# A change to a kernel

A Trainium2 kernel in raw Bass. Each change is traced through the code before it is run; then its result is given, and at the end why.

## The inputs

From the reference program:

~~~python
kernel_name = 'mk_gnn_preln_d2_gnn_r16_4a58ac'
~~~

The reference program's inputs, by name, type and shape:

~~~text
x: float32 [5000, 64]
src: int32 [165000]
dst: int32 [165000]
edge_attr_64: float32 [165000, 64]
edge_weight: float32 [165000]
L0_gnn_encW: float32 [64, 64]
L0_gnn_encb: float32 [64]
L0_gnn_eencW: float32 [64, 64]
L0_gnn_eencb: float32 [64]
L0_gnn_convW1: float32 [4, 64, 128]
L0_gnn_convb1: float32 [4, 128]
L0_gnn_convLnG: float32 [4, 128]
L0_gnn_convLnB: float32 [4, 128]
L0_gnn_convW2: float32 [4, 128, 64]
L0_gnn_convb2: float32 [4, 64]
L0_gnn_t: float32 [4]
L0_gnn_normG: float32 [4, 64]
L0_gnn_normB: float32 [4, 64]
L0_gnn_linW: float32 [64, 64]
L0_gnn_linb: float32 [64]
~~~

## The kernel

This version passes the check below. Parts that the changes do not touch are left out, as marked.

~~~python
from contextlib import ExitStack
import concourse.bass as bass
from concourse import mybir
F32 = mybir.dt.float32
BF16 = mybir.dt.bfloat16
I32 = mybir.dt.int32
ALU = mybir.AluOpType
ACT = mybir.ActivationFunctionType
AX_X = mybir.AxisListType.X
P = 128
N, D, E, L = 5000, 64, 165000, 4
D2 = 2 * D
NT = N // 125
NPAD = P * NT
K = 12
W = P * K
NW = 54
HALF = NW * W
EPAD = 2 * HALF
GT = 4
NG = K // GT
GC = GT * P
B_REAL = E - HALF - (NW - 1) * W
# ... lines 24 to 30 stand in the diff
EPS = 1e-7
LN_EPS = 1e-5
NC_CHUNK = 5
CT = NT // NC_CHUNK
MC = 10
MT = NT // MC
ACCS = 5
ZCOLS = EPAD * D // (P * NW * L)
TRASH = NPAD
XT = 5
ROWS = EPAD // W
ROWS_REAL = E // W
assert B_PARTS * K == B_REAL and NPAD == 5120 and CPART * CTILE == FLAT and ZCOLS * P * NW * L == EPAD * D
class Chain:
    def __init__(self, eng, sem, base=0):
        self.eng, self.sem, self.base, self.n = eng, sem, base, 0
    def __call__(self, ins):
        self.n += 1
        ins.then_inc(self.sem, 1)
        self.eng.wait_ge(self.sem, self.base + self.n)
def gnn(nc, x, src, dst, edge_attr, edge_weight, encW, encb, eencW, eencb, W1, b1, lnG, lnB, W2, b2,
        t, normG, normB, linW, linb, out):
    def dram(name, shape, dt=F32):
        return nc.dram_tensor(name, shape, dt).ap()
    src_flat = dram("src_flat", [EPAD])
# ... lines 56 to 62 stand in the diff
    acc = [dram(f"acc{i}", [NPAD + P, D]) for i in range(ACCS)]
    ZROW = EPAD
    with ExitStack() as whole:
        def sb(name, shape, dt=F32, ctx=whole):
            return ctx.enter_context(nc.sbuf_tensor(name, shape, dt))[tuple([slice(None)] * len(shape))]
        def sem(name):
            return whole.enter_context(nc.semaphore(name))
        ident = sb("ident", [P, P])
        ones = sb("ones", [P, P])
        attrW = sb("attrW", [P, P])
        attrB = sb("attrB", [P, 1])
        last_idx = sb("last_idx", [P, NT], I32)
        first_idx = sb("first_idx", [P, NT], I32)
        win_hot = sb("win_hot", [P, NW])
        patch_i = sb("patch_i", [P, 3], I32)
        cpen = sb("cpen", [1, 1])
        x_acc = sb("x_acc", [P, NT, D])
        h_cur = sb("h_cur", [P, NT, D])
        W1s = sb("W1s", [D + 1, L, D2])
        W2s = sb("W2s", [D2, L, D])
        lnGs = sb("lnGs", [D2, L])
        lnBs = sb("lnBs", [D2, L])
        ln_eps = sb("ln_eps", [P, 1])
        b2s = sb("b2s", [P, L, D])
        nGs = sb("nGs", [P, L, D])
        nBs = sb("nBs", [P, L, D])
        ts = sb("ts", [P, L])
        linWs = sb("linWs", [D, D])
        linbs = sb("linbs", [P, D])
        stats = sb("stats", [P, 3, NT])
        zeros = sb("zeros", [P, ZCOLS])
        zl = whole.enter_context(nc.psum_tensor("zl", [P, W], F32))[:, :]
        rx = whole.enter_context(nc.psum_tensor("rx", [P, W], F32))[:, :]
        turn = whole.enter_context(nc.psum_tensor("turn", [P, 1024], F32))[:, :]
        ps = [bank[:, i * 512:(i + 1) * 512] for bank, count in ((zl, 3), (rx, 3), (turn, 2)) for i in range(count)]
# ... lines 98 to 111 stand in the diff
            cnt_i = sb("cnt_i", [P, NT], I32, c)
            cnt_r = sb("cnt_r", [P, NT], F32, c)
            before = sb("before", [P, NT], F32, c)
            has = sb("has", [P, NT], F32, c)
            rows = sb("rows", [P, NT, CTILE], F32, c)
            b_first_i = sb("b_first_i", [P, 1], I32, c)
            b_first = sb("b_first", [P, 1], F32, c)
            b_cnt = sb("b_cnt", [P, 2], F32, c)
            b_spot = sb("b_spot", [P, 2], F32, c)
            b_last = sb("b_last", [P, 2], F32, c)
            win_i = sb("win_i", [P, NW], I32, c)
            win_f = sb("win_f", [P, NW], F32, c)
            win_le = sb("win_le", [P, NW], F32, c)
            pen_end = sb("pen_end", [1, 16], BF16, c)
            cpen_b = sb("cpen_b", [1, 1], BF16, c)
            zero = sb("zero", [P, (NT + 1) * D], F32, c)
# ... lines 128 to 170 stand in the diff
                    sp.wait_ge(out_pen, 32)
                    sp.dma_start(cpen_b[:, :], run_pen[HALF:HALF + 1].unsqueeze(0)).then_inc(in_cpen, 16)
# ... lines 173 to 206 stand in the diff
                                    ALU.subtract).then_inc(norm_g, 1)
                    g.wait_ge(norm_v, 3)
                    g.wait_ge(norm_a, 1)
# ... lines 210 to 220 stand in the diff
                    with nc.allow_non_contiguous_dma("columns of parameters, once"):
                        a.dma_start(attrB[0:D, :], eencb.unsqueeze(1)).then_inc(in_par, 16)
                        a.dma_start(attrB[D:D2, :], eencb.unsqueeze(1)).then_inc(in_par, 16)
                        a.dma_start(lnGs[:, :], lnG.rearrange("l d -> d l")).then_inc(in_par, 16)
                        a.dma_start(lnBs[:, :], lnB.rearrange("l d -> d l")).then_inc(in_par, 16)
                    a.dma_start(W1s[0:D, :, :], W1.rearrange("l k m -> k l m")).then_inc(in_par, 16)
                    a.dma_start(W1s[D:D + 1, :, :], b1.unsqueeze(0)).then_inc(in_par, 16)
                    a.dma_start(W2s[:, :, :], W2.rearrange("l k m -> k l m")).then_inc(in_par, 16)
                    a.dma_start(b2s.rearrange("p l d -> p (l d)"),
                                b2.rearrange("l d -> (l d)").partition_broadcast(P)).then_inc(in_par, 16)
                    for dest, v in ((nGs, normG), (nBs, normB)):
                        a.dma_start(dest[:, 0:L - 1, :].rearrange("p l d -> p (l d)"),
                                    v[1:L, :].rearrange("l d -> (l d)").partition_broadcast(P)).then_inc(in_par, 16)
                        a.dma_start(dest[:, L - 1, :], v[0, :].partition_broadcast(P)).then_inc(in_par, 16)
# ... lines 235 to 345 stand in the diff
                    link(v.scalar_tensor_tensor(out=b_spot[:, 1:2], in0=b_spot[:, 0:1], scalar=-float(NT),
                                                in1=b_first[:, 0:1], op0=ALU.mult, op1=ALU.add))
                    v.tensor_copy(patch_i[:, 2:3], b_spot[:, 1:2])
                    v.tensor_scalar(b_last[:, 0:1], ps[0][:, 0:1], -1.0, None, ALU.add)
                    link(v.tensor_scalar(b_last[:, 1:2], ps[0][:, 0:1], -1.0 - W, None, ALU.add))
                    v.tensor_copy(patch_i[:, 0:1], b_last[:, 0:1])
                    v.tensor_copy(patch_i[:, 1:2], b_first[:, 0:1])
                    v.tensor_scalar(win_le[:, :], win_f[:, :], b_last[:, 0:1], None, ALU.is_le)
                    link(v.tensor_scalar(win_hot[:, :], win_f[:, :], b_last[:, 1:2], None, ALU.is_gt))
# ... lines 355 to 369 stand in the diff
                                                op0=ALU.add, op1=ALU.mult))
                    link(v.scalar_tensor_tensor(out=before[:, :], in0=before[:, :], scalar=float(EPAD), in1=node[:, :],
                                                op0=ALU.add, op1=ALU.add))
                    link(v.tensor_copy(first_idx[:, :], before[:, :]))
                    link(v.scalar_tensor_tensor(out=cnt_t[:, :], in0=cnt_r[:, :], scalar=-1.0 - ZROW, in1=has[:, :],
                                                op0=ALU.add, op1=ALU.mult))
                    link(v.tensor_scalar(cnt_t[:, :], cnt_t[:, :], float(ZROW), None, ALU.add))
                    link(v.tensor_copy(last_idx[:, :], cnt_t[:, :]))
        with ExitStack() as c:
            xg = [sb(f"xg{i}", [P, K, 2, D], F32, c) for i in range(2)]
            ea = [sb(f"ea{i}", [P, 2, K, D], F32, c) for i in range(2)]
            at = sb("at", [P, NG, GC], F32, c)
            idx = [sb(f"idx{i}", [P, 2, K], I32, c) for i in range(2)]
# ... lines 383 to 389 left out
            st_all = sb("st_all", [P, 2, 2, K, D2], F32, c)
# ... lines 391 to 398 left out
            lncur = sb("lncur", [D2, 2], F32, c)
            W1c = sb("W1c", [D + 1, D2], F32, c)
            W2c = sb("W2c", [D2, D], F32, c)
            prow = sb("prow", [1, 4, D2], F32, c)
# ... lines 403 to 413 left out
            y = sb("y", [P, MT, D2], F32, c)
            sqjunk = sb("sqjunk", [P, MT, D2], BF16, c)
# ... lines 416 to 427 left out
            pads_ok, in_lists, list_step, lists_ok, out_lists = (
                sem(n) for n in ("pads_ok", "in_lists", "list_step", "lists_ok", "out_lists"))
            xg_in = [[sem(f"xg_in{i}_{gr}") for gr in range(NG)] for i in range(2)]
            ea_in, idx_in, rp_in, st_out = (
                [sem(f"{n}{i}") for i in range(2)] for n in ("ea_in", "idx_in", "rp_in", "st_out"))
            z_ps, u_ok, l_ok, diff_ok, ex_ok, max_ok, sums_ok, back_ps, back_sb = (
                sem(n) for n in ("z_ps", "u_ok", "l_ok", "diff_ok", "ex_ok", "max_ok", "sums_ok", "back_ps", "back_sb"))
            dve_step, node_step, centre_step, den_ok, tcur_ok, gather_go = (
                sem(n) for n in ("dve_step", "node_step", "centre_step", "den_ok", "tcur_ok", "gather_go"))
            carry_ok, prow_ps, pold_in, pdiff_ok, pexp_ok, pnew_ok, patched = (
                sem(n) for n in ("carry_ok", "prow_ps", "pold_in", "pdiff_ok", "pexp_ok", "pnew_ok", "patched"))
            dn_in = [sem(f"dn_in{i}") for i in range(MC)]
            hin_ok, hinT_ps, hinT_sb, y_ps, ysum_ok, yroot_ok, y_ok, yT_ps, zT_sb, o_ps = (
                sem(n) for n in ("hin_ok", "hinT_ps", "hinT_sb", "y_ps", "ysum_ok", "yroot_ok", "y_ok", "yT_ps", "zT_sb",
                                 "o_ps"))
            x_ok, xsum_ok, xroot_ok, ha_ok, h_ok, tab_out = (
                sem(n) for n in ("x_ok", "xsum_ok", "xroot_ok", "ha_ok", "h_ok", "tab_out"))
            at_ps, at_sb, heads_zero, load_go = sem("at_ps"), sem("at_sb"), sem("heads_zero"), sem("load_go")
# ... lines 446 to 448 left out
            with nc.Block() as block:
                @block.sync
                def _(sp):
# ... lines 452 to 454 left out
                    def load(g, w, b, parts=P):
# ... lines 456 to 465 left out
                        for h in range(2):
                            sp.dma_start(rp[b][h * D:(h + 1) * D, :], run_pen[bass.ds(h * HALF + w * W, W + 1)]
                                         .partition_broadcast(D)).then_inc(rp_in[b], 16)
                    sums_v = sums[0:EPAD, :].rearrange("(h w p k) c -> h w p (k c)", h=2, w=NW, p=P)
# ... lines 470 to 474 left out
                    head_pieces = run_head[0:EPAD, :].rearrange("(g p i) d -> g p (i d)", g=L * NW, p=P)
                    def clear(g):
                        sp.dma_start(head_pieces[g], zeros[:, :]).then_inc(heads_zero, 16)
                    def store_nodes(k):
                        sp.dma_start(h_tab.rearrange("(p t) d -> p t d", t=NT)[:, k * MT:(k + 1) * MT, :],
                                     h_cur[:, k * MT:(k + 1) * MT, :]).then_inc(tab_out, 16)
# ... lines 481 to 488 left out
                    with sp.Fori(0, L) as l:
# ... lines 490 to 503 left out
                        sp.dma_start(pold.rearrange("p a d -> p (a d)"), sums[bass.ds(last, 1), :]).then_inc(pold_in, 16)
                        sp.dma_start(hrow[:, :], h_tab[bass.ds(split, 1), :]).then_inc(pold_in, 16)
                        sp.wait_ge(pnew_ok, l + 1)
                        sp.dma_start(h_tab[bass.ds(split, 1), :], hnew[:, :]).then_inc(patched, 16)
                        sp.wait_ge(patched, 32 * l + 16)
                        sp.dma_start(h_cur[:, bass.ds(split_t, 1), :], h_tab.rearrange("(p t) d -> p t d", t=NT)
                                     [:, bass.ds(split_t, 1), :]).then_inc(patched, 16)
                        for b in range(2):
                            load((l + 1) * NW + b, b, b)
                        for k in range(MC):
                            sp.wait_ge(h_ok, MC * l + k + 1)
# ... lines 515 to 520 stand in the diff
                        sp.wait_ge(ea_in[b], 32 * (PAIRS * L + 1))
                        sp.wait_ge(rp_in[b], 32 * (PAIRS * L + 1))
                @block.gpsimd
                def _(g_):
                    def window(g, i, l, b):
                        g_.wait_ge(idx_in[b], 32 * (l * PAIRS + i + 1))
                        g_.sem_inc(gather_go, 1)
                        for k in range(K):
                            if k % GT == 0:
                                g_.wait_ge(z_ps, NG * g + k // GT + 1 - NG * 2 + Z0)
                                g_.sem_inc(gather_go, 1)
                            for h in range(2):
                                g_.indirect_dma_start(xg[b][:, k, h, :], None, h_tab[:, :], bass.IndirectOffsetOnAxis(
                                    ap=idx[b][:, h, k:k + 1], axis=0)).then_inc(xg_in[b][k // GT], 16)
                    with g_.Fori(0, L) as l:
# ... lines 536 to 543 left out
                        for t_ in range(NT):
                            g_.indirect_dma_start(dn[:, t_, :], None, sums[:, :], bass.IndirectOffsetOnAxis(
                                ap=last_idx[:, t_:t_ + 1], axis=0)).then_inc(dn_in[t_ // MT], 16)
                @block.tensor
                def _(pe):
                    pe.sem_inc(z_ps, Z0)
                    pe.sem_inc(back_ps, BP0)
                    def forward(g, i, l, b):
                        pe.wait_ge(ea_in[b], 32 * (l * PAIRS + i + 1))
                        for gr in range(NG):
# ... lines 554 to 556 left out
                            for j in range(GT):
                                for h in range(2):
                                    ins = pe.matmul(ps[6 + (b + gr) % 2][h * D:(h + 1) * D, j * P:(j + 1) * P],
                                                    ea[b][:, h, gr * GT + j, :], ident[:, :], start=True, stop=True)
                            ins.then_inc(at_ps, 1)
                        pe.wait_ge(diff_ok, g + D0)
                        for gr in range(NG):
                            pe.wait_ge(at_sb, NG * g + gr + 1 + A0)
                            pe.matmul(ps[gr][:, :], attrW[:, :], at[:, gr, :], start=True, stop=True)
                            pe.wait_ge(xg_in[b][gr], 32 * GT * (l * PAIRS + i + 1))
# ... lines 567 to 584 left out
                    with pe.Fori(0, L) as l:
# ... lines 586 to 603 left out
                        base = MC * l
                        for k in range(MC + 1):
                            if k < MC:
                                pe.wait_ge(hin_ok, base + k + 1)
# ... lines 608 to 612 left out
                            if k:
                                pe.wait_ge(y_ok, base + k)
# ... lines 615 to 617 left out
                            if k < MC:
                                pe.wait_ge(hinT_sb, base + k + 1)
# ... lines 620 to 623 left out
                            if k:
                                pe.wait_ge(zT_sb, base + k)
                                if k > 1:
                                    pe.wait_ge(x_ok, base + k - 1)
# ... lines 628 to 632 left out
                def _(a):
                    a.wait_ge(pads_ok, 2)
                    whole_rows = ROWS_REAL * W
                    for dest, lst in ((src_i, src), (wgt_n, edge_weight)):
                        for r0, r1 in ((0, 96), (96, ROWS_REAL)):
                            a.dma_start(dest[r0:r1, :], lst[r0 * W:r1 * W].rearrange("(r i) -> r i", i=W)).then_inc(in_lists, 16)
                        a.dma_start(dest[ROWS_REAL:ROWS, 0:E - whole_rows], lst[whole_rows:E].unsqueeze(0)).then_inc(in_lists, 16)
# ... lines 640 to 645 left out
                    def logits(g, i, l, b):
                        for gr in range(NG):
                            a.wait_ge(z_ps, NG * (g - 1) + gr + 1 + Z0)
                            a.wait_ge(at_ps, NG * g + gr + 1)
                            a.activation(at[:, gr, :], ps[6 + (b + gr) % 2][:, :], ACT.Copy).then_inc(at_sb, 1)
# ... lines 651 to 670 left out
                    def exponentials(g):
                        a.wait_ge(diff_ok, g + 1 + D0)
                        a.activation(step[:, :], step[:, :], ACT.Exp, scale=-1.0)
                        a.activation(rx[:, :], rx[:, :], ACT.Exp, scale=-1.0).then_inc(ex_ok, 1)
                    with a.Fori(0, L) as l:
# ... lines 676 to 691 left out
                        a.activation(pdiff[:, :, :], pdiff[:, :, :], ACT.Exp, scale=-1.0).then_inc(pexp_ok, 1)
                        base = MC * l
                        for k in range(MC + 3):
                            if k < MC:
                                a.wait_ge(hinT_ps, base + k + 1)
                                a.activation(hinT[0:D, :], ps[0][0:D, :], ACT.Copy).then_inc(hinT_sb, 1)
                            if 0 < k <= MC:
                                a.wait_ge(yT_ps, base + k)
                                if k > 1:
                                    a.wait_ge(o_ps, base + k - 1)
                                a.activation(zT[:, :], ps[3][:, :], ACT.Relu, scale=lncur[:, 0:1], bias=lncur[:, 1:2]
                                             ).then_inc(zT_sb, 1)
                            if k < MC:
                                a.wait_ge(y_ps, base + k + 1)
                                for j in range(MT):
                                    ins = a.activation(sqjunk[:, j, :], ps[6 + k % 2][:, j * P:(j + 1) * P], ACT.Square,
                                                       accum_out=yroot[:, k % 2, j:j + 1])
                                ins.then_inc(ysum_ok, 1)
                                a.wait_ge(ysum_ok, base + k + 1)
                                a.activation(yroot[:, k % 2, :], yroot[:, k % 2, :], ACT.Sqrt, scale=1.0 / D2, bias=ln_eps[:, 0:1]
                                             ).then_inc(yroot_ok, 1)
                            if 1 < k < MC + 2:
                                a.wait_ge(x_ok, base + k - 1)
                                for j in range(MT):
                                    ins = a.activation(sqjunk[:, j, 0:D], x_acc[:, (k - 2) * MT + j, :], ACT.Square,
                                                       accum_out=xroot[:, k % 2, j:j + 1])
                                ins.then_inc(xsum_ok, 1)
                                a.wait_ge(xsum_ok, base + k - 1)
                                a.activation(xroot[:, k % 2, :], xroot[:, k % 2, :], ACT.Sqrt, scale=1.0 / D, bias=ln_eps[:, 0:1]
                                             ).then_inc(xroot_ok, 1)
                            if k > 2:
                                cs = slice((k - 3) * MT, (k - 2) * MT)
                                a.wait_ge(ha_ok, base + k - 2 + 1)
                                a.activation(h_cur[:, cs, :], h_cur[:, cs, :], ACT.Relu).then_inc(h_ok, 1)
                @block.vector
                def _(v):
# ... lines 728 to 732 left out
                    def window(g, w, i, l, b):
# ... lines 734 to 741 left out
                        v.tensor_tensor(rx[:, :], segmax[:, :], zl[:, :], ALU.subtract).then_inc(diff_ok, 1)
# ... lines 743 to 747 left out
                        v.tensor_tensor_scan(den[b][:, :], keep[b][:, :], rx[:, :], start2[:, 0:1],
                                             ALU.mult, ALU.add).then_inc(den_ok, 1)
                        link(v.scalar_tensor_tensor(out=rx[:, :], in0=u[b][:, :], scalar=EPS, in1=rx[:, :],
                                                    op0=ALU.add, op1=ALU.mult))
                        v.tensor_tensor_scan(num[b][:, :], keep[b][:, :], rx[:, :], start2[:, 1:2],
                                             ALU.mult, ALU.add).then_inc(sums_ok, 1)
# ... lines 754 to 793 left out
                    with v.Fori(0, L) as l:
# ... lines 795 to 807 left out
                        v.tensor_scalar(tcur[:, 1:2], tcur[:, 0:1], EPS, None, ALU.mult).then_inc(tcur_ok, 1)
# ... lines 809 to 819 left out
                        v.tensor_tensor(pdiff[:, 1, :], pmax[:, :], prow[:, 3, D:D2], ALU.subtract).then_inc(pdiff_ok, 1)
# ... lines 821 to 830 left out
                        base = MC * l
                        for k in range(MC + 3):
                            if k < MC:
                                cs = slice(k * MT, (k + 1) * MT)
                                v.wait_ge(dn_in[k], 16 * MT * (l + 1))
                                if k > 1:
                                    v.wait_ge(hinT_ps, base + k - 1)
                                agg = hin[:, k % 2, :, :]
                                link(v.reciprocal(agg, dn[:, cs, 0:D]))
                                v.tensor_tensor(agg, dn[:, cs, D:D2], agg, ALU.mult).then_inc(hin_ok, 1)
                            if 1 < k < MC + 2:
                                cs = slice((k - 2) * MT, (k - 1) * MT)
                                v.wait_ge(o_ps, base + k - 1)
                                v.tensor_tensor(x_acc[:, cs, :], x_acc[:, cs, :], ps[2][:, 0:MT * D].rearrange("p (t d) -> p t d", d=D),
                                                ALU.add).then_inc(x_ok, 1)
                            if 0 < k <= MC:
                                v.wait_ge(yroot_ok, base + k)
                                if k > 1:
                                    v.wait_ge(yT_ps, base + k - 1)
                                link(v.reciprocal(yinv[:, :], yroot[:, (k - 1) % 2, :]))
                                v.tensor_tensor(y[:, :, :], ps[6 + (k - 1) % 2].rearrange("p (t d) -> p t d", d=D2),
                                                yinv.unsqueeze(2).broadcast_to([P, MT, D2]), ALU.mult).then_inc(y_ok, 1)
                            if k > 2:
                                cs = slice((k - 3) * MT, (k - 2) * MT)
                                v.wait_ge(xroot_ok, base + k - 2)
# ... lines 856 to 865 left out
        with ExitStack() as c:
            TW = 2 * K
            TB = 8
            NB = NG
            ST = TW - XT
            SIZES = [min(TB, ST - TB * q) for q in range(NB)]
# ... lines 872 to 887 left out
            row_i = sb("row_i", [P, P], I32, c)
# ... lines 889 to 900 left out
            tabs = [x_acc, h_cur]
# ... lines 902 to 919 left out
            with nc.Block() as block:
# ... lines 921 to 971 left out
                def _(g_):
# ... lines 973 to 976 left out
                    g_.affine_select(out=tri[:, :], in_=tri[:, :], compare_op=ALU.is_gt, fill=0.0, base=0,
                                     pattern=[[-1, P]], channel_multiplier=1).then_inc(ftri, 1)
# ... lines 979 to 1097 left out
                def _(a):
                    a.sem_inc(v_sb, V0)
                    a.sem_inc(gh_sb, GS0)
                    for k in range(MC + 1):
# ... lines 1102 to 1106 left out
                        if k:
                            a.wait_ge(fc_ok, k)
                            for j in range(MT):
                                ins = a.activation(squares[:, j, :], h_cur[:, (k - 1) * MT + j, :], ACT.Square,
                                                   accum_out=froot[:, (k - 1) % 2, j:j + 1])
# ... lines 1112 to 1119 left out
                    def rows(w, b):
# ... lines 1121 to 1148 left out
                def _(v):
# ... lines 1150 to 1196 left out
                    def compare(w, i, b, q, link):
# ... lines 1198 to 1200 left out
                        tiles = [(n, (q * TB + n) // 2, (q * TB + n) % 2) for n in range(SIZES[q])]
# ... lines 1202 to 1221 left out
                    def hots(w, i, b, link):
# ... lines 1223 to 1288 left out
~~~

## The check

Each version is built for the chip and then run in the instruction-level simulator with its race detector on. The run must end, and the outputs must be finite and agree with the reference within bounds. A version can fail by a data race, a semaphore race, a deadlock, NaN or inf, wrong values, a read of memory that it has not written, or a refusal by the build. The simulator fills memory that was never written with NaN and refuses most reads of bytes that still belong to an earlier tile.

## Change 1, to the kernel above

~~~diff
--- before.py
+++ after.py
@@ -24,7 +24,7 @@
 B_PARTS = B_REAL // K
 FLAT = EPAD // P
 FLAT_REAL = E - (P - 1) * FLAT
-CTILE = 108
+CTILE = 432
 CPART = FLAT // CTILE
 TILES = P * CPART
 BIG = float(2.0 ** 126)
@@ -56,7 +56,6 @@
     src_tile, wgt_tile, lo_tile, hi_tile = (dram(f"{n}_tile", [EPAD]) for n in ("src", "wgt", "lo", "hi"))
     dst_tab = dram("dst_tab", [TILES + 1, CTILE])
     run_pen = dram("run_pen", [EPAD + 16], BF16)
-    cnt_tab = dram("cnt_tab", [NPAD])
     h_tab = dram("h_tab", [NPAD, D])
     sums = dram("sums", [EPAD + P, D2])
     run_head = dram("run_head", [EPAD + NPAD, D])
@@ -98,14 +97,22 @@
         with ExitStack() as c:
             dflat_i = sb("dflat_i", [P, FLAT], I32, c)
             dflat = sb("dflat", [P, FLAT], F32, c)
-            dprev = sb("dprev", [P, FLAT], F32, c)
+            same = sb("same", [P, FLAT], F32, c)
             pen = sb("pen", [P, FLAT], BF16, c)
             padrow = sb("padrow", [1, CTILE], F32, c)
-            tdiag = sb("tdiag", [P, CPART, P], F32, c)
-            tlast_b = sb("tlast_b", [P, TILES], F32, c)
-            junk = sb("junk", [P, TILES], F32, c)
-            signs = sb("signs", [P, TILES], BF16, c)
-            node_h = sb("node_h", [P, NT], F32, c)
+            down = sb("down", [P, P], F32, c)
+            row_i = sb("node_row_i", [P, P + 1], I32, c)
+            row_t_i = sb("node_col_i", [P, NT], I32, c)
+            row40 = sb("row40", [P, P + 1], F32, c)
+            row_t = sb("row_t", [P, NT], F32, c)
+            upto = sb("upto", [P, CPART, P + 1], F32, c)
+            beyond = sb("beyond", [P, CPART, P], F32, c)
+            equal = sb("equal", [P, CPART, P], F32, c)
+            rest = sb("rest", [P, CPART], F32, c)
+            upto_n = sb("upto_n", [P, CPART], F32, c)
+            steps = sb("steps", [P, CPART, NT], F32, c)
+            end1 = sb("end1", [P, 1], F32, c)
+            junk = sb("junk", [P, CTILE], F32, c)
             node_i = sb("node_i", [P, NT], I32, c)
             node = sb("node", [P, NT], F32, c)
             cnt_t = sb("cnt_t", [P, NT], F32, c)
@@ -128,43 +135,35 @@
             encWs = sb("encWs", [D, D], F32, c)
             encbs = sb("encbs", [P, D], F32, c)
             xn = sb("xn", [P, NT, D], F32, c)
-            xnT = sb("xnT", [D, 2, 512], F32, c)
+            xnT = sb("xnT", [D, 2, 2, 512], F32, c)
             cleared, pool_made, id_made = sem("cleared"), sem("pool_made"), sem("id_made")
-            in_dst, in_par, in_x, in_enc, in_bfirst = (
-                sem(f"in_{n}") for n in ("dst", "par", "x", "enc", "bfirst"))
-            in_prev, tdiag_ok, in_cnt, in_cpen = (sem(n) for n in ("in_prev", "tdiag_ok", "in_cnt", "in_cpen"))
-            assert TILES == 3 * 512
-            out_tabs, out_dst, out_pen, out_cnt = (
-                sem(f"out_{n}") for n in ("tabs", "dst", "pen", "cnt"))
-            dst_f, pen_f, tlast_ps, bcnt_ok, bcnt_ps, tiles_ok, cnt_ok = (
-                sem(f"has_{n}") for n in ("dstf", "penf", "tlastps", "bcnt", "bcntps", "tiles", "cnt"))
-            tlast_sb, xnT_ps, xnT_sb, enc_ps, enc_sb = (
-                sem(f"has_{n}") for n in ("tlastsb", "xnTps", "xnTsb", "encps", "encsb"))
+            in_dst, in_par, in_x, in_enc, in_bfirst, in_cpen = (
+                sem(f"in_{n}") for n in ("dst", "par", "x", "enc", "bfirst", "cpen"))
+            out_tabs, out_dst, out_pen, out_h = (
+                sem(f"out_{n}") for n in ("tabs", "dst", "pen", "h"))
+            dst_f, pen_f, bcnt_ok, bcnt_ps, tiles_ok, cnt_ok = (
+                sem(f"has_{n}") for n in ("dstf", "penf", "bcnt", "bcntps", "tiles", "cnt"))
+            hots_ok, tiles_ps, end1_ok, prev_ps, before_ps = (
+                sem(f"has_{n}") for n in ("hots", "tilesps", "end1", "prevps", "beforeps"))
+            xnT_ps, xnT_sb, enc_ps, enc_sb = (
+                sem(f"has_{n}") for n in ("xnTps", "xnTsb", "encps", "encsb"))
             g_cleared, norm_v, norm_a, norm_g = (sem(n) for n in ("g_cleared", "norm_v", "norm_a", "norm_g"))
-            RG = 2
+            RG = 5
             in_rows = [sem(f"in_rows{i}") for i in range(RG)]
             set_step = sem("set_step")
-            node_ok, signs_ok = sem("node_ok"), sem("signs_ok")
-            N_CLEAR = 5
-            SIGNED = range(17, NT)
+            N_CLEAR = 7
             with nc.Block() as block:
                 @block.sync
                 def _(sp):
                     real = (P - 1) * FLAT
                     sp.wait_ge(cleared, 1)
-                    sp.dma_start(dflat_i[0:P - 1, :], dst[0:real].rearrange("(p i) -> p i", i=FLAT)).then_inc(in_dst, 16)
+                    for p0, p1 in ((0, 112), (112, P - 1)):
+                        sp.dma_start(dflat_i[p0:p1, :], dst[p0 * FLAT:p1 * FLAT].rearrange("(p i) -> p i", i=FLAT)
+                                     ).then_inc(in_dst, 16)
                     sp.dma_start(dflat_i[P - 1:P, 0:FLAT_REAL], dst[real:E].unsqueeze(0)).then_inc(in_dst, 16)
-                    sp.wait_ge(g_cleared, 1)
-                    sp.dma_start(h_cur[0:N // NT, :, :].rearrange("p t d -> p (t d)"),
-                                 x.rearrange("(p t) d -> p (t d)", t=NT)).then_inc(in_x, 16)
-                    sp.dma_start(encWs[:, :], encW).then_inc(in_enc, 16)
-                    sp.dma_start(encbs[:, :], encb.partition_broadcast(P)).then_inc(in_enc, 16)
-                    sp.wait_ge(cleared, N_CLEAR)
-                    sp.wait_ge(g_cleared, 3)
-                    sp.dma_start(sums[ZROW:ZROW + P, 0:D], ones[:, 0:D]).then_inc(out_tabs, 16)
-                    sp.dma_start(sums[ZROW:ZROW + P, D:D2], zero[:, 0:D]).then_inc(out_tabs, 16)
-                    for a in acc:
-                        sp.dma_start(a.rearrange("(p t) d -> p (t d)", p=P), zero[:, :]).then_inc(out_tabs, 16)
+                    sp.wait_ge(dst_f, 1)
+                    sp.dma_start(dst_tab[0:TILES, :].rearrange("(p j) e -> p (j e)", p=P), dflat[:, :]).then_inc(out_dst, 16)
+                    sp.dma_start(dst_tab[TILES:TILES + 1, :], padrow[:, :]).then_inc(out_dst, 16)
                     sp.wait_ge(pen_f, 1)
                     sp.dma_start(run_pen[0:EPAD].rearrange("(p i) -> p i", i=FLAT), pen[:, :]).then_inc(out_pen, 16)
                     sp.dma_start(run_pen[EPAD:EPAD + 16].unsqueeze(0), pen_end[:, :]).then_inc(out_pen, 16)
@@ -173,34 +172,27 @@
                     for k in range(NC_CHUNK):
                         sp.wait_ge(enc_sb, k + 1)
                         sp.dma_start(h_tab.rearrange("(p t) d -> p t d", t=NT)[:, k * CT:(k + 1) * CT, :],
-                                     h_cur[:, k * CT:(k + 1) * CT, :]).then_inc(out_tabs, 16)
-                    sp.wait_ge(cnt_ok, 1)
-                    sp.dma_start(cnt_tab.rearrange("(p t) -> p t", t=NT), cnt_r[:, :]).then_inc(out_cnt, 16)
-                    sp.wait_ge(out_cnt, 16)
-                    sp.dma_start(before[0:1, 1:NT], cnt_tab[0:NT - 1].unsqueeze(0)).then_inc(in_cnt, 16)
-                    sp.dma_start(before[1:P, :], cnt_tab[NT - 1:NT - 1 + (P - 1) * NT]
-                                .rearrange("(p t) -> p t", t=NT)).then_inc(in_cnt, 16)
-                    sp.wait_ge(out_tabs, 16 * (2 + ACCS + NC_CHUNK))
+                                     h_cur[:, k * CT:(k + 1) * CT, :]).then_inc(out_h, 16)
+                    sp.wait_ge(cleared, N_CLEAR)
+                    sp.wait_ge(g_cleared, 1)
+                    sp.dma_start(sums[ZROW:ZROW + P, 0:D], ones[:, 0:D]).then_inc(out_tabs, 16)
+                    sp.dma_start(sums[ZROW:ZROW + P, D:D2], zero[:, 0:D]).then_inc(out_tabs, 16)
+                    for a in acc:
+                        sp.dma_start(a.rearrange("(p t) d -> p (t d)", p=P), zero[:, :]).then_inc(out_tabs, 16)
+                    sp.wait_ge(out_h, 16 * NC_CHUNK)
                 @block.gpsimd
                 def _(g):
+                    g.dma_start(b_first_i[:, :], dst[HALF:HALF + 1].partition_broadcast(P)).then_inc(in_bfirst, 16)
+                    g.iota(row_i[:, :], [[NT, P + 1]], 0, 0).then_inc(pool_made, 1)
+                    g.iota(row_t_i[:, :], [[1, NT]], -NT, 0).then_inc(pool_made, 1)
                     g.iota(node_i[:, :], [[1, NT]], 0, NT).then_inc(pool_made, 1)
                     g.iota(win_i[:, :], [[W, NW]], HALF, 0).then_inc(pool_made, 1)
-                    g.dma_start(b_first_i[:, :], dst[HALF:HALF + 1].partition_broadcast(P)).then_inc(in_bfirst, 16)
-                    g.memset(h_cur[:, :, :], 0.0).then_inc(g_cleared, 1)
-                    g.wait_ge(cleared, 2)
+                    g.wait_ge(cleared, 4)
                     g.affine_select(out=ident[:, :], in_=ident[:, :], compare_op=ALU.not_equal, fill=1.0, base=0,
                                     pattern=[[-1, P]], channel_multiplier=1).then_inc(id_made, 1)
-                    dst_flat = dst_tab.rearrange("a b -> (a b)")
-                    g.memset(dprev[:, :], -1.0).then_inc(g_cleared, 1)
+                    g.affine_select(out=down[:, :], in_=down[:, :], compare_op=ALU.not_equal, fill=1.0, base=1,
+                                    pattern=[[-1, P]], channel_multiplier=1).then_inc(id_made, 1)
                     g.memset(zero[:, :], 0.0).then_inc(g_cleared, 1)
-                    g.wait_ge(g_cleared, 2)
-                    g.wait_ge(dst_f, 1)
-                    g.dma_start(dst_flat[0:EPAD].rearrange("(p i) -> p i", i=FLAT), dflat[:, :]).then_inc(out_dst, 16)
-                    g.dma_start(dst_tab[TILES:TILES + 1, :], padrow[:, :]).then_inc(out_dst, 16)
-                    g.wait_ge(out_dst, 32)
-                    g.dma_start(dprev[0:1, 1:FLAT], dst_flat[0:FLAT - 1].unsqueeze(0)).then_inc(in_prev, 16)
-                    g.dma_start(dprev[1:P, :], dst_flat[FLAT - 1:FLAT - 1 + (P - 1) * FLAT]
-                                .rearrange("(p i) -> p i", i=FLAT)).then_inc(in_prev, 16)
                     g.wait_ge(norm_v, 1)
                     per_node = [P, NT, D]
                     g.tensor_tensor(xn[:, :, :], h_cur[:, :, :], stats[:, 0, :].unsqueeze(2).broadcast_to(per_node),
@@ -210,11 +202,18 @@
                     g.tensor_tensor(xn[:, :, :], xn[:, :, :], stats[:, 2, :].unsqueeze(2).broadcast_to(per_node),
                                     ALU.mult).then_inc(norm_g, 1)
                     g.wait_ge(tiles_ok, 1)
+                    g.wait_ge(out_dst, 32)
                     for t in range(NT):
                         g.indirect_dma_start(rows[:, t, :], None, dst_tab[:, :], bass.IndirectOffsetOnAxis(
                             ap=cnt_i[:, t:t + 1], axis=0)).then_inc(in_rows[t * RG // NT], 16)
                 @block.scalar
                 def _(a):
+                    a.wait_ge(cleared, 2)
+                    for p0, p1 in ((0, 112), (112, N // NT)):
+                        a.dma_start(h_cur[p0:p1, :, :].rearrange("p t d -> p (t d)"),
+                                    x[p0 * NT:p1 * NT, :].rearrange("(p t) d -> p (t d)", t=NT)).then_inc(in_x, 16)
+                    a.dma_start(encWs[:, :], encW).then_inc(in_enc, 16)
+                    a.dma_start(encbs[:, :], encb.partition_broadcast(P)).then_inc(in_enc, 16)
                     a.wait_ge(cleared, N_CLEAR)
                     a.dma_start(attrW[0:D, 0:D], eencW).then_inc(in_par, 16)
                     a.dma_start(attrW[D:D2, D:D2], eencW).then_inc(in_par, 16)
@@ -235,111 +234,124 @@
                     a.dma_start(ts[:, :], t.partition_broadcast(P)).then_inc(in_par, 16)
                     a.dma_start(linWs[:, :], linW).then_inc(in_par, 16)
                     a.dma_start(linbs[:, :], linb.partition_broadcast(P)).then_inc(in_par, 16)
-                    a.wait_ge(node_ok, 1)
-                    a.wait_ge(tlast_sb, 3)
-                    for n in SIGNED:
-                        a.activation(signs[:, :], tlast_b[:, :], ACT.Sign, bias=node_h[:, n:n + 1], scale=-1.0,
-                                     accum_out=cnt_t[:, n:n + 1]).then_inc(signs_ok, 1)
-                        a.wait_ge(signs_ok, n - SIGNED[0] + 1)
-                        if n == SIGNED[7]:
-                            a.wait_ge(norm_g, 1)
-                            a.activation(x_acc[:, :, :], xn[:, :, :], ACT.Square).then_inc(norm_a, 1)
-                        if n == SIGNED[14]:
-                            a.wait_ge(norm_v, 2)
-                            a.activation(stats[:, 1, :], stats[:, 1, :], ACT.Sqrt).then_inc(norm_a, 1)
+                    a.wait_ge(norm_g, 1)
+                    a.activation(x_acc[:, :, :], xn[:, :, :], ACT.Square).then_inc(norm_a, 1)
+                    a.wait_ge(norm_v, 2)
+                    a.activation(stats[:, 1, :], stats[:, 1, :], ACT.Sqrt).then_inc(norm_a, 1)
                     for k in range(NC_CHUNK):
                         for half in range(2):
                             a.wait_ge(xnT_ps, 2 * k + half + 1)
-                            if k and not half:
-                                a.wait_ge(enc_ps, k)
-                            a.activation(xnT[:, half, :], ps[4 + half][0:D, :], ACT.Relu).then_inc(xnT_sb, 1)
+                            if k > 1 and not half:
+                                a.wait_ge(enc_ps, k - 1)
+                            a.activation(xnT[:, k % 2, half, :], ps[2 + 2 * (k % 2) + half][0:D, :], ACT.Relu).then_inc(xnT_sb, 1)
                     a.wait_ge(in_par, 16 * 17)
                 @block.tensor
                 def _(pe):
                     pe.wait_ge(cleared, N_CLEAR)
-                    pe.wait_ge(id_made, 1)
-                    pe.wait_ge(tdiag_ok, 1)
-                    for i in range(3):
-                        pe.matmul(ps[1 + i][:, :], ones[:, :],
-                                  tdiag.rearrange("p j q -> p (j q)")[:, i * 512:(i + 1) * 512],
-                                  start=True, stop=True).then_inc(tlast_ps, 1)
+                    pe.wait_ge(id_made, 2)
+                    pe.wait_ge(hots_ok, 1)
+                    for j in range(CPART):
+                        pe.matmul(ps[0][:, 0:NT], beyond[:, j, :], ones[:, 0:NT], start=j == 0, stop=False)
+                        ins = pe.matmul(ps[0][:, 0:NT], equal[:, j, :], steps[:, j, :], start=False, stop=j == CPART - 1)
+                    ins.then_inc(tiles_ps, 1)
+                    pe.wait_ge(end1_ok, 1)
+                    pe.matmul(ps[1][:, 0:1], down[:, :], end1[:, :], start=True, stop=True).then_inc(prev_ps, 1)
+                    def turn_rows(k):
+                        if k > 1:
+                            pe.wait_ge(xnT_sb, 2 * k - 2)
+                        for i in range(CT):
+                            ins = pe.transpose(ps[2 + 2 * (k % 2) + i // GT][0:D, i % GT * P:(i % GT + 1) * P],
+                                               xn[:, k * CT + i, :], ident[:, :])
+                            if i % GT == GT - 1:
+                                ins.then_inc(xnT_ps, 1)
+                    def encode(k):
+                        pe.wait_ge(xnT_sb, 2 * k + 2)
+                        if k > 1:
+                            pe.wait_ge(enc_sb, k - 1)
+                        for i in range(CT):
+                            ins = pe.matmul(ps[6 + k % 2][:, i * D:(i + 1) * D],
+                                            xnT[:, k % 2, i // GT, i % GT * P:(i % GT + 1) * P], encWs[:, :],
+                                            start=True, stop=True)
+                        ins.then_inc(enc_ps, 1)
                     pe.wait_ge(norm_g, 2)
                     pe.wait_ge(in_enc, 32)
+                    turn_rows(0)
                     for k in range(NC_CHUNK):
-                        if k:
-                            pe.wait_ge(xnT_sb, 2 * k)
-                        for i in range(CT):
-                            ins = pe.transpose(ps[4 + i // GT][0:D, i % GT * P:(i % GT + 1) * P], xn[:, k * CT + i, :],
-                                               ident[:, :])
-                            if i % GT == GT - 1:
-                                ins.then_inc(xnT_ps, 1)
-                        pe.wait_ge(xnT_sb, 2 * k + 2)
-                        if k:
-                            pe.wait_ge(enc_sb, k)
-                        for i in range(CT):
-                            ins = pe.matmul(ps[6][:, i * D:(i + 1) * D], xnT[:, i // GT, i % GT * P:(i % GT + 1) * P],
-                                            encWs[:, :], start=True, stop=True)
-                        ins.then_inc(enc_ps, 1)
+                        if k + 1 < NC_CHUNK:
+                            turn_rows(k + 1)
+                        encode(k)
                     pe.wait_ge(bcnt_ok, 2)
+                    pe.wait_ge(tiles_ok, 1)
                     pe.matmul(ps[0][:, 0:2], ones[:, :], b_cnt[:, :], start=True, stop=True).then_inc(bcnt_ps, 1)
+                    pe.wait_ge(cnt_ok, 1)
+                    pe.wait_ge(pen_f, 1)
+                    pe.matmul(ps[1][:, 0:1], down[:, :], cnt_r[:, NT - 1:NT], start=True, stop=True).then_inc(before_ps, 1)
                 @block.vector
                 def _(v):
-                    for buf, value in ((dflat_i[:, :], 8191), (ident[:, :], 0.0),
-                                       (ones[:, :], 1.0), (attrW[:, :], 0.0), (zeros[:, :], 0.0)):
+                    v.memset(dflat_i[96:P, :], 8191).then_inc(cleared, 1)
+                    for buf, value in ((h_cur[96:P, :, :], 0.0), (ident[:, :], 0.0), (down[:, :], 0.0), (ones[:, :], 1.0), (attrW[:, :], 0.0),
+                                       (zeros[:, :], 0.0)):
                         v.memset(buf, value).then_inc(cleared, 1)
                     link = Chain(v, set_step)
                     v.memset(padrow[:, :], 8191.0)
-                    v.memset(before[:, :], 0.0)
-                    link(v.memset(pen_end[:, :], -BIG))
-                    v.wait_ge(in_dst, 32)
-                    v.wait_ge(cleared, N_CLEAR)
+                    v.memset(pen_end[:, :], -BIG)
+                    v.wait_ge(pool_made, 4)
+                    v.tensor_copy(row40[:, :], row_i[:, :])
+                    v.tensor_copy(row_t[:, :], row_t_i[:, :])
+                    v.tensor_copy(node[:, :], node_i[:, :])
+                    link(v.tensor_copy(win_f[:, :], win_i[:, :]))
+                    v.wait_ge(in_dst, 48)
                     v.tensor_copy(dflat[:, :], dflat_i[:, :]).then_inc(dst_f, 1)
                     v.wait_ge(dst_f, 1)
-                    v.wait_ge(id_made, 1)
-                    ends = dflat.rearrange("p (j e) -> p j e", e=CTILE)[:, :, CTILE - 1:CTILE]
-                    v.tensor_tensor(tdiag[:, :, :], ends.broadcast_to([P, CPART, P]),
-                                    ident.unsqueeze(1).broadcast_to([P, CPART, P]), ALU.mult).then_inc(tdiag_ok, 1)
-                    for i in range(3):
-                        v.wait_ge(tlast_ps, i + 1)
-                        v.tensor_copy(tlast_b[:, i * 512:(i + 1) * 512], ps[1 + i][:, :]).then_inc(tlast_sb, 1)
-                    v.wait_ge(pool_made, 2)
-                    v.tensor_copy(node[:, :], node_i[:, :])
-                    link(v.tensor_copy(win_f[:, :], win_i[:, :]))
-                    v.tensor_scalar(node_h[:, :], node[:, :], 0.5, None, ALU.add).then_inc(node_ok, 1)
-                    v.wait_ge(tlast_sb, 3)
-                    for n in range(SIGNED[0]):
-                        link(v.tensor_scalar(junk[:, :], tlast_b[:, :], node[:, n:n + 1], None, ALU.is_le, ALU.add,
-                                             accum_out=cnt_t[:, n:n + 1]))
-                        if n == 0:
-                            v.wait_ge(in_x, 16)
-                            link(v.tensor_reduce(stats[:, 0, :], h_cur[:, :, :], AX_X, ALU.add))
-                            v.tensor_scalar(stats[:, 0, :], stats[:, 0, :], 1.0 / D, None, ALU.mult).then_inc(norm_v, 1)
-                        if n == 7:
-                            v.wait_ge(norm_a, 1)
-                            link(v.tensor_reduce(stats[:, 1, :], x_acc[:, :, :], AX_X, ALU.add))
-                            v.tensor_scalar(stats[:, 1, :], stats[:, 1, :], 1.0 / D, LN_EPS, ALU.mult, ALU.add
-                                            ).then_inc(norm_v, 1)
-                        if n == 12:
-                            v.wait_ge(norm_a, 2)
-                            v.reciprocal(stats[:, 2, :], stats[:, 1, :]).then_inc(norm_v, 1)
-                    v.wait_ge(signs_ok, len(SIGNED))
-                    signed = cnt_t[:, SIGNED[0]:NT]
-                    link(v.tensor_scalar(signed, signed, 0.5, 0.5 * TILES, ALU.mult, ALU.add))
-                    v.tensor_copy(cnt_i[:, :], cnt_t[:, :]).then_inc(tiles_ok, 1)
+                    ends = dflat.rearrange("p (j e) -> p j e", e=CTILE)[:, :, CTILE - 1]
+                    for j in range(CPART):
+                        ins = v.tensor_scalar(upto[:, j, :], row40[:, :], dflat[:, (j + 1) * CTILE - 1:(j + 1) * CTILE],
+                                              None, ALU.is_le, ALU.add, accum_out=upto_n[:, j:j + 1])
+                    link(ins)
+                    v.tensor_scalar(beyond[:, :, :], upto[:, :, 0:P], -1.0, 1.0, ALU.mult, ALU.add)
+                    v.tensor_tensor(equal[:, :, :], upto[:, :, 0:P], upto[:, :, 1:P + 1], ALU.subtract)
+                    link(v.scalar_tensor_tensor(out=rest[:, :], in0=upto_n[:, :], scalar=-float(NT), in1=ends,
+                                                op0=ALU.mult, op1=ALU.add))
+                    for j in range(CPART):
+                        ins = v.tensor_scalar(steps[:, j, :], row_t[:, :], rest[:, j:j + 1], None, ALU.is_ge)
+                    ins.then_inc(hots_ok, 1)
+                    v.wait_ge(in_x, 32)
+                    link(v.tensor_reduce(stats[:, 0, :], h_cur[:, :, :], AX_X, ALU.add))
+                    v.tensor_scalar(stats[:, 0, :], stats[:, 0, :], 1.0 / D, None, ALU.mult).then_inc(norm_v, 1)
+                    v.wait_ge(tiles_ps, 1)
+                    v.tensor_copy(cnt_t[:, :], ps[0][:, 0:NT])
+                    v.tensor_copy(cnt_i[:, :], ps[0][:, 0:NT]).then_inc(tiles_ok, 1)
+                    v.tensor_scalar(end1[:, :], dflat[:, FLAT - 1:FLAT], 1.0, None, ALU.add).then_inc(end1_ok, 1)
+                    v.wait_ge(norm_a, 1)
+                    link(v.tensor_reduce(stats[:, 1, :], x_acc[:, :, :], AX_X, ALU.add))
+                    v.tensor_scalar(stats[:, 1, :], stats[:, 1, :], 1.0 / D, LN_EPS, ALU.mult, ALU.add
+                                    ).then_inc(norm_v, 1)
+                    v.tensor_tensor(same[:, 1:FLAT], dflat[:, 1:FLAT], dflat[:, 0:FLAT - 1], ALU.is_equal)
+                    v.wait_ge(norm_a, 2)
+                    v.reciprocal(stats[:, 2, :], stats[:, 1, :]).then_inc(norm_v, 1)
+                    v.wait_ge(prev_ps, 1)
+                    link(v.scalar_tensor_tensor(out=same[:, 0:1], in0=ps[1][:, 0:1], scalar=-1.0, in1=dflat[:, 0:1],
+                                                op0=ALU.add, op1=ALU.is_equal))
+                    v.tensor_scalar(pen[:, :], same[:, :], -0.5, 2.0 * BIG, ALU.add, ALU.mult).then_inc(pen_f, 1)
+                    v.wait_ge(pen_f, 1)
                     v.wait_ge(in_bfirst, 16)
                     link(v.tensor_copy(b_first[:, :], b_first_i[:, :]))
-                    v.tensor_scalar(junk[:, 0:FLAT], dflat[:, :], b_first[:, 0:1], None, ALU.is_le, ALU.add,
+                    v.tensor_scalar(same[:, :], dflat[:, :], b_first[:, 0:1], None, ALU.is_le, ALU.add,
                                     accum_out=b_cnt[:, 0:1]).then_inc(bcnt_ok, 1)
                     v.tensor_tensor(b_cnt[:, 1:2], node[:, 0:1], b_first[:, 0:1], ALU.is_le).then_inc(bcnt_ok, 1)
-                    v.wait_ge(in_prev, 32)
-                    v.wait_ge(bcnt_ok, 1)
-                    link(v.tensor_tensor(junk[:, 0:FLAT], dflat[:, :], dprev[:, :], ALU.is_equal))
-                    v.tensor_scalar(pen[:, :], junk[:, 0:FLAT], -0.5, 2.0 * BIG, ALU.add, ALU.mult).then_inc(pen_f, 1)
-                    v.wait_ge(pen_f, 1)
+                    def encoded(k):
+                        v.wait_ge(enc_ps, k + 1)
+                        v.tensor_tensor(h_cur[:, k * CT:(k + 1) * CT, :], ps[6 + k % 2].rearrange("p (t d) -> p t d", d=D),
+                                        encbs.unsqueeze(1).broadcast_to([P, CT, D]), ALU.add).then_inc(enc_sb, 1)
+                    def count(i):
+                        v.wait_ge(in_rows[i], 16 * NT // RG)
+                        for n in range(i * NT // RG, (i + 1) * NT // RG):
+                            link(v.tensor_scalar(junk[:, :], rows[:, n, :], node[:, n:n + 1], None, ALU.is_le, ALU.add,
+                                                 accum_out=cnt_r[:, n:n + 1]))
                     for k in range(NC_CHUNK):
-                        v.wait_ge(enc_ps, k + 1)
-                        v.tensor_tensor(h_cur[:, k * CT:(k + 1) * CT, :], ps[6].rearrange("p (t d) -> p t d", d=D),
-                                        encbs.unsqueeze(1).broadcast_to([P, CT, D]), ALU.add).then_inc(enc_sb, 1)
+                        encoded(k)
+                        if k % 2:
+                            count(k // 2)
                     v.wait_ge(enc_sb, NC_CHUNK)
                     v.wait_ge(bcnt_ps, 1)
                     link(v.tensor_scalar(b_spot[:, 0:1], ps[0][:, 1:2], -1.0, None, ALU.add))
@@ -355,15 +367,14 @@
                     link(v.tensor_tensor(win_hot[:, :], win_hot[:, :], win_le[:, :], ALU.mult))
                     v.wait_ge(in_cpen, 16)
                     link(v.tensor_copy(cpen[:, :], cpen_b[:, :]))
-                    for n in range(NT):
-                        if n % (NT // RG) == 0:
-                            v.wait_ge(in_rows[n * RG // NT], 16 * NT // RG)
-                        link(v.tensor_scalar(junk[:, 0:CTILE], rows[:, n, :], node[:, n:n + 1], None, ALU.is_le, ALU.add,
-                                             accum_out=cnt_r[:, n:n + 1]))
+                    for i in range(2, RG):
+                        count(i)
                     v.scalar_tensor_tensor(out=cnt_r[:, :], in0=cnt_t[:, :], scalar=float(CTILE), in1=cnt_r[:, :],
                                            op0=ALU.mult, op1=ALU.add).then_inc(cnt_ok, 1)
                     v.wait_ge(cnt_ok, 1)
-                    v.wait_ge(in_cnt, 32)
+                    v.tensor_copy(before[:, 1:NT], cnt_r[:, 0:NT - 1])
+                    v.wait_ge(before_ps, 1)
+                    link(v.tensor_copy(before[:, 0:1], ps[1][:, 0:1]))
                     link(v.tensor_tensor(has[:, :], cnt_r[:, :], before[:, :], ALU.is_gt))
                     link(v.tensor_tensor(before[:, :], before[:, :], node[:, :], ALU.subtract))
                     link(v.scalar_tensor_tensor(out=before[:, :], in0=before[:, :], scalar=-float(EPAD), in1=has[:, :],
@@ -515,6 +526,7 @@
                             store_nodes(k)
                     sp.wait_ge(tab_out, 16 * MC * L + 16)
                     sp.wait_ge(out_lists, 16 * 5)
+                    sp.wait_ge(out_tabs, 16 * (2 + ACCS))
                     sp.wait_ge(heads_zero, 16 * L * NW)
                     for b in range(2):
                         sp.wait_ge(idx_in[b], 32 * (PAIRS * L + 1))
~~~

### Trace

1. Hunks, in the diff's order.
- Constants: `CTILE` 108 to 432, so FLAT = 165888/128 = 1296, CPART = 3, TILES = 384.
- DRAM: `cnt_tab` is removed and `dst_tab` becomes [385, 432].
- Setup buffers: `dprev`, `tdiag`, `tlast_b`, `signs`, `node_h` go. `same`, `down`, `row_i`, `row_t_i`, `row40`, `row_t`, `upto`, `beyond`, `equal`, `rest`, `upto_n`, `steps`, `end1` come. `rows` grows fourfold, `xnT` doubles.
- Semaphores: `out_h`, `hots_ok`, `tiles_ps`, `end1_ok`, `prev_ps`, `before_ps` are new; RG is 5; N_CLEAR is 7.
- sync: split `dst` loads, `dst_tab` stores, h_tab stores on `out_h`; the `out_tabs` stores move after them, and the block's last wait is on `out_h`.
- gpsimd: iotas, `down`, later gathers.
- scalar: loads of x and encoder, no Sign loop, double-buffered `xnT`.
- tensor: ps[0] count group, ps[1] shifts, pipelined encoder on ps[2..7].
- vector: new counting, `same`, `count(i)`, and `before` from ps[1].
- Main block: sync waits `out_tabs` 16*(2+ACCS) after the layer loop.

2. Does SBUF still hold it? Persistent tiles add up to about 31.3 KB. The setup tiles come to about 129 KB: `rows` 40*432*4 = 69120, `zero` 10496, `xn` 10240, `xnT` 8192, three 5184-byte tiles, and the rest. The total of about 160 KB is below the roughly 208 KiB that the Trainium skill on SBUF calls usable. Closed.

3. Clears. The vector increments of `cleared` are dflat_i[96:], h_cur[96:], ident, down, ones, attrW, zeros: seven. sync waits 1, scalar 2, gpsimd 4 (ident and down), and the others 7. dflat_i rows 0..111, 112..126 and 127 columns 0..407 come by three DMAs, `in_dst` 48; the tail keeps 8191. h_cur rows 0..124 come by two DMAs, `in_x` 32, and rows 125..127 stay 0. No byte is left unwritten.

4. Is the tile count right? For end value e, `upto[r] = (40r <= e)` and `upto_n = floor(e/40)+1`, so `rest = e mod 40 - 40`. `steps[c] = (c-40 >= rest)` is c >= e mod 40. `beyond[r]` is 40r > e, and `equal[r]` picks r = floor(e/40). The six matmuls thus sum (node >= e) over 128 partitions and j = 0..2, with `start` only at j = 0. For e = 8191, upto is all ones and both selectors are 0. The gather index is at most 381 of 385 rows. Values are right.

5. Orders inside it: `link(ins)` covers the three accumulators, `rest` is linked before `steps`, and `hots_ok` is on the last `steps`. The tensor engine waits `hots_ok`, `id_made` 2 and `cleared` 7. `cnt_i` carries `tiles_ok`, and gpsimd also waits `out_dst` 32. `padrow` is set by vector before `dst_f`, on a FIFO engine. Closed.

6. Shift matrix: base 1 + p - c = 0 gives down[p, p+1] = 1, so ps[1][c] = end1[c-1], and 0 at c = 0. After -1 the first row compares with -1. `pen` reads `same` after a link. `same` is overwritten only after `pen_f`. For `before_ps` the operand is cnt_r[:, 39]; the wait on `cnt_ok` covers it, and `pen_f` frees ps[1]. Matmul into ps[0] waits `tiles_ok`, after vector's reads of the bank. Each instruction has one PSUM input. Closed.

7. Encoder pipeline. `turn_rows(0)` fills ps[2], ps[3]; `turn_rows(1)` fills ps[4], ps[5]; `turn_rows(2)` waits `xnT_sb` 2, which is chunk 0 read. Scalar at k = 2 waits `enc_ps` 1 before reusing xnT[:,0]. `encode(2)` waits `enc_sb` 1 before ps[6]. At k = 4 the waits are `xnT_sb` 6, `enc_ps` 3, `enc_sb` 3, all reached by chunk 2. Could it lock? Vector's `count(0)` after `encoded(1)` needs gathers that wait only on `tiles_ok` and `out_dst`, both earlier. No cycle.

8. Gathers: t*5//40 gives 8 per semaphore, and the wait is 16*40//5 = 128. The counts run for i = 0, 1 in the loop (k = 1, 3) and 2..4 afterwards. All 40 columns are covered.

9. Normalisation chain: norm_v 1, norm_g 1, norm_a 1, norm_v 2, norm_a 2, norm_v 3, norm_g 2. Each waiter's producer precedes it. `encWs` and `encbs` arrive under `in_enc` 32, which the tensor engine waits on. Closed.

10. The moved stores. sync issues `sums[ZROW:ZROW + P, 0:D]` from `ones`, the D:D2 half from `zero`, then five `acc` stores from `zero[:, :]`, seven increments of 16 on `out_tabs`. Before the change the block ended with `sp.wait_ge(out_tabs, ...)`. Now it ends with `sp.wait_ge(out_h, 16 * NC_CHUNK)`. Does `out_h` 80 imply `out_tabs`? The five h_tab stores were issued earlier and have their own semaphore, so no. The Trainium skill on DMA says that a DMA's data has landed once its full count has arrived, and that placing two DMAs on the same queue is not a substitute for waiting on it.

11. Does anything touch those bytes before `out_tabs` is waited? `zero` belongs to the setup ExitStack `c`, so its space returns when that closes. It sat at about 131 to 141 KB. The main block's tiles: xg 24576, ea 24576, at 6144, idx 192, st_all 24576, u, den and num pairs at 6144 each, step and segmax, on top of 31.3 KB; that comes to about 154 KB, so some main tile very likely covers the old `zero`. The engines write these tiles from the first windows on. The only printed wait on `out_tabs` in the main block follows all four layers. The five stores read about 6.7 MB out of `zero`, issued once the encoder has finished, while vector has only some 24 counts and a tail left.

12. A second access: `g_.indirect_dma_start(dn[:, t_, :], None, sums[:, :], ...last_idx...)` reads row ZROW for nodes with no edges. Its writer is the `out_tabs` pair. The end wait on sync comes after layer 3's gathers, so it orders none of them. Lines 536 to 543 are left out, but they are unchanged, and the printed code gives them no earlier `out_tabs` wait. In time the pair lands long before, yet no printed wait on `out_tabs` orders it. The `acc` tables themselves are covered by the late wait.

13. Weighing. Counts, shifts, banks and semaphores of the new arithmetic close. What stands open is the removed completion wait: setup DMAs still reading `zero` while its space is reused, and the `sums` pad rows read without their semaphore. The first is met earliest. Whether the detector judges by ordering or by overlap in time leaves some room for a pass. The forecast is a data race.

Verdict before the run: it fails with a data race (chance of passing: 32 in 100).

### Result

The version passed the check. It also gave the right result on a Trainium2 chip.

## Why change 1 passed

A near version failed with a data race:

~~~text
RaceCondition: Serialization hazard (Pool instruction with Q7 core 0 writing SBUF partitions 96-111 then Pool instruction with Q7 core 6 writing SBUF partitions 96-111): the earlier instruction is Pool instruction #5 and engine Pool is only synchronized with Pool instructions through #4 when the current instruction issues; two Q7 cores both reading, or both writing, the same 16 SBUF partitions at the same time can corrupt data and hang the Pool engine (seen on trn2 hardware). Make the Pool engine wait for the earlier instruction's completion before it issues the current one.
Earlier instruction:
[cut]
~~~

From that version to this one (the hunks that bear on the fault; 2 others are left out):

~~~diff
--- before.py
+++ after.py
@@ -183,5 +183,4 @@
                 @block.gpsimd
                 def _(g):
-                    g.memset(h_cur[96:P, :, :], 0.0).then_inc(g_cleared, 1)
                     g.dma_start(b_first_i[:, :], dst[HALF:HALF + 1].partition_broadcast(P)).then_inc(in_bfirst, 16)
                     g.iota(row_i[:, :], [[NT, P + 1]], 0, 0).then_inc(pool_made, 1)
@@ -189,5 +188,5 @@
                     g.iota(node_i[:, :], [[1, NT]], 0, NT).then_inc(pool_made, 1)
                     g.iota(win_i[:, :], [[W, NW]], HALF, 0).then_inc(pool_made, 1)
-                    g.wait_ge(cleared, 3)
+                    g.wait_ge(cleared, 4)
                     g.affine_select(out=ident[:, :], in_=ident[:, :], compare_op=ALU.not_equal, fill=1.0, base=0,
                                     pattern=[[-1, P]], channel_multiplier=1).then_inc(id_made, 1)
@@ -210,5 +209,5 @@
                 @block.scalar
                 def _(a):
-                    a.wait_ge(g_cleared, 1)
+                    a.wait_ge(cleared, 2)
                     for p0, p1 in ((0, 112), (112, N // NT)):
                         a.dma_start(h_cur[p0:p1, :, :].rearrange("p t d -> p (t d)"),
@@ -291,5 +290,5 @@
                 def _(v):
                     v.memset(dflat_i[96:P, :], 8191).then_inc(cleared, 1)
-                    for buf, value in ((ident[:, :], 0.0), (down[:, :], 0.0), (ones[:, :], 1.0), (attrW[:, :], 0.0),
+                    for buf, value in ((h_cur[96:P, :, :], 0.0), (ident[:, :], 0.0), (down[:, :], 0.0), (ones[:, :], 1.0), (attrW[:, :], 0.0),
                                        (zeros[:, :], 0.0)):
                         v.memset(buf, value).then_inc(cleared, 1)
~~~

The easiest break is clearing `h_cur` rows 96 to 127. The near version did it with `g.memset(h_cur[96:P, :, :], 0.0)` on Pool. Counted from start partition 96, core 0 writes partitions 96-111. The message's earlier instruction is exactly such a writer, and this is the only printed Pool compute operand in that block starting at 96. The second instruction, core 6 on 96-111, starts at partition 0; it is likely `g.iota(row_i[:, :], ...)`, the next compute instruction. Pool did not wait for the memset before it, so its cores could overlap.

The rule comes from the message: two Q7 cores must not both write the same 16 partitions at once. The Trainium skill on GPSIMD adds that consecutive Pool instructions are no barrier between cores.

Here `(h_cur[96:P, :, :], 0.0)` is in the Vector list, second on `cleared`. The scalar queue's `a.wait_ge(cleared, 2)` therefore precedes the x loads, and `g.wait_ge(cleared, 4)` covers `ident` and `down`. The Pool compute operands printed in the block now all start at partition 0, so each core keeps its own partitions. In the kernel before change 1, `g.memset(h_cur[:, :, :], 0.0)` also started at 0.

The trace in hindsight. The forecast was wrong. Step 11 turned "very likely covers the old `zero`" into a fault. Its sizes were wrong: two `xg` buffers of `[P, K, 2, D]` are 12288 bytes together, not 24576, and the same holds for `ea`, an excess of 24576 bytes. Less that excess, step 11's own list comes to about 130 KB, not 154 KB. That ends just below `zero`, which does lie near 131 to 141 KB, but the list leaves out tiles such as `y` and takes the sizes of `u`, `den`, `num`, `step` and `segmax` from lines that are left out, so the overlap is likely and not shown.

Steps 10 and 12 are right that `sp.wait_ge(out_h, 16 * NC_CHUNK)` does not imply `out_tabs`, and that no printed wait on `out_tabs` comes before the gathers of the `sums` pad rows. The passing version still ends the setup block without a wait on `out_tabs`, and it still has no wait on it before those gathers. The run flagged neither, and why is not shown. Step 13 ranked the reuse of `zero` first and made it the forecast, although its overlap rested on step 11's sizes.

Step 7 says that the gathers wait only on `tiles_ok` and `out_dst`. They also stand behind Pool's waits on `norm_v` 3 and `norm_a` 1 in the same queue. Vector gives `norm_v` 3 before `encoded(0)`, so the conclusion that there is no cycle holds.

Step 3 counted `cleared` correctly but did not ask why Vector clears `h_cur[96:P, :, :]`. No step compared the start partitions of neighbouring Pool instructions.

To carry over. When a partial-partition clear is placed on Pool or moved off it, compare the start partitions of neighbouring Pool instructions and look for a completion wait between those that differ. Add up tile shapes before claiming that a reused slot overlaps an unfinished DMA.
